# A change to a kernel

A Trainium2 kernel in raw Bass. Each change is traced through the code before it is run; then its result is given, and at the end why.

## The inputs

From the reference program:

~~~python
kernel_name = 'mk_cond_resid_d1_seqx_r2_3a38c0'
_drawn_inputs = setup_inputs
def setup_inputs(seed: int=0):
    np.random.seed(seed)
    _w = jnp.asarray
    def _rec_inputs():
        import jax
        import jax.numpy as jnp
        _rk = jax.random.key(seed)
        x = -0.0003929 + 0.9999 * jax.random.normal(jax.random.fold_in(_rk, 1), (8, 1024, 512), jnp.float32)
        _lenS = 1024 - jax.random.randint(jax.random.fold_in(_rk, 7), (8,), 0, max(1, 1024 // 4) + 1, jnp.int32)
        _lenS2 = 1024 - jax.random.randint(jax.random.fold_in(_rk, 8), (8,), 0, max(1, 1024 // 4) + 1, jnp.int32)
        itok_BxS_2_50255 = jax.random.randint(jax.random.fold_in(_rk, 11), (8, 1024), 2, 25128, jnp.int32)
        cond_1024 = -0.00920427 + 1.00102 * jax.random.normal(jax.random.fold_in(_rk, 12), (8, 512), jnp.float32)
        return (x, itok_BxS_2_50255, cond_1024)
    x, itok_BxS_2_50255, cond_1024 = _rec_inputs()
    def _L0_cond_setup():
        import jax, jax.numpy as jnp
        import numpy as np
        HASH_PRIME = 5099
        MIN_CAPACITY = 4
        key = jax.random.key(seed)
        ks = jax.random.split(key, 8)
        B, T, D, F, E = (8, 1024, 512, 1024, 16)
        return {'x': jax.random.normal(ks[0], (B, T, D), dtype=jnp.float32), 'token_ids': jax.random.randint(ks[1], (B, T), 0, 50257, dtype=jnp.int32), 'shift_state': jax.random.normal(ks[2], (B, D), dtype=jnp.float32), 'time_maa_k': jax.random.uniform(ks[3], (D,), dtype=jnp.float32), 'time_maa_r': jax.random.uniform(ks[4], (D,), dtype=jnp.float32), 'w_recept': jax.random.normal(ks[5], (D, D), dtype=jnp.float32) * 0.02, 'w_key': jax.random.normal(ks[6], (E, D, F), dtype=jnp.float32) * 0.02, 'w_value': jax.random.normal(ks[7], (E, F, D), dtype=jnp.float32) * 0.02}
    _L0_cond_all = _L0_cond_setup()
    _L0_cond_in = {k: v for k, v in _L0_cond_all.items() if k in ('time_maa_k', 'time_maa_r', 'w_recept', 'w_key', 'w_value')}
    del _L0_cond_all
    return {'x': x, 'itok_BxS_2_50255': itok_BxS_2_50255, 'cond_1024': cond_1024, 'L0_cond_time_maa_k': _L0_cond_in['time_maa_k'], 'L0_cond_time_maa_r': _L0_cond_in['time_maa_r'], 'L0_cond_w_recept': _L0_cond_in['w_recept'], 'L0_cond_w_key': _L0_cond_in['w_key'], 'L0_cond_w_value': _L0_cond_in['w_value']}
def setup_inputs(seed=0):
    import zlib
    import numpy as np
    out = dict(_drawn_inputs(seed))
    spreads = {}
    factors = {'cond_1024': 8.0, 'L0_cond_time_maa_r': 8.0, 'L0_cond_w_recept': 6.101}
    for name, (base, spread) in spreads.items():
        noise = np.random.default_rng([zlib.crc32(name.encode()), seed]).standard_normal(out[name].shape)
        drawn = base * np.exp(spread * noise) if base else spread * noise
        out[name] = jnp.asarray(drawn.astype(out[name].dtype))
    for name, factor in factors.items():
        out[name] = (out[name] * factor).astype(out[name].dtype)
    return out
~~~

## The kernel

This version passes the check below. Parts that the changes do not touch are left out, as marked.

~~~python
import math
from contextlib import ExitStack
import concourse.bass as bass
from concourse import mybir
F32 = mybir.dt.float32
F32R = mybir.dt.float32r
BF16 = mybir.dt.bfloat16
I32 = mybir.dt.int32
ALU = mybir.AluOpType
ACT = mybir.ActivationFunctionType
AX_X = mybir.AxisListType.X
HASH_PRIME = 5099
P = 128
RAW_SLOTS = 3
H_SLOTS = 3
X_SLOTS = 3
BLOCK = 32
MIX_SLOTS = 5
JB = 2
def moe_token_shift(nc, x, pairs, xs_t, ids, maa_k, maa_r, w_recept_t, w_key, w_value, out, gates):
    B, T = ids.shape
    E, D, F = w_key.shape
    N = B * T
    C = N // E
    J = N // P
    ST = C // P
    A = N // P
    G = N // C
    Q = P // BLOCK
    DQ = D // Q
    SB = C // BLOCK
    GB = T // C
    JG = J // JB
    KD, KF = D // P, F // P
    assert E & (E - 1) == 0 and E * C == N and T & (T - 1) == 0 and T % J == 0 and T % C == 0
    assert D == 512 and F == 2 * D and ST == KD == Q == 4 and KF == 8 and G == 16
    assert DQ == KD * BLOCK
    unhash = pow(HASH_PRIME, -1, E)
    CHUNK = F
    FPC = CHUNK // D
    NCH = KD + KF // FPC
    N_CONST = 8
    PE_COUNT, PE_DROP, PE_INVERT, PE_SPREAD = 12, 22, 41, 44
    DVE_ROUTE = (6, 8, 14, 16, 18, 19, 24, 25, 26, 28, 29, 30, 32, 33, 34, 36, 37, 42, 45)
    HALF = C // 2
    WARM = 8
    SIG_AFTER = [g * KD + min(5 + g, 2 * KD - 1) for g in range(G)]
    FIRST_XK = (60, 61, 62, 63)
    FIRST_KEY = (46, 49, 52, 55)
    with ExitStack() as ctx:
        def sb(name, shape, dt):
            return ctx.enter_context(nc.sbuf_tensor(name, shape, dt))
        def psum(name):
            return ctx.enter_context(nc.psum_tensor(name, [P, 512], F32))
        def sem(name):
            return ctx.enter_context(nc.semaphore(name))
        ident = sb("ident", [P, P], F32)
        maar = sb("maar", [P, KD], F32)
        keep_r = sb("keep_r", [P, KD], F32)
        maak = sb("maak", [P, KD], F32)
        sigmoid_table = sb("sigmoid_table", [P, 1], F32)
        mask = sb("mask", [P, A], F32)
        row_tok = sb("row_tok", [P, A], I32)
        row_pair = sb("row_pair", [P, E * SB], I32)
        raw = sb("raw", [P, RAW_SLOTS, CHUNK], F32)
        gate = sb("gate", [P, ST, D], F32)
        phase1_words = []
        with ExitStack() as phase1:
            def p1(name, shape, dt=F32):
                phase1_words.append(math.prod(shape[1:]))
                return phase1.enter_context(nc.sbuf_tensor(name, shape, dt))
# ... lines 72 to 75 left out
            mix = p1("mix", [P, MIX_SLOTS, C])
            xr_hi = p1("xr_hi", [P, 2, KD, C], F32R)
            xr_lo = p1("xr_lo", [P, 2, KD, C], F32R)
        pair_odd = sb("pair_odd", [P, SB, 2 * DQ], F32)
        wv_hi = sb("wv_hi", [P, KF, D], F32R)
        wv_lo = sb("wv_lo", [P, KF, D], F32R)
        hid = sb("hid", [P, H_SLOTS, C], F32)
        h_hi = sb("h_hi", [P, KF, C], F32R)
        h_lo = sb("h_lo", [P, KF, C], F32R)
        sb("phase1_rest", [P, sum(phase1_words) - 4 * KF * C - H_SLOTS * C - SB * 2 * DQ], F32)
        with ExitStack() as routing:
            def rt(name, shape, dt=F32):
                return routing.enter_context(nc.sbuf_tensor(name, shape, dt))
# ... lines 89 to 96 left out
            totals = rt("totals", [P, E], BF16)
            drop_total = rt("drop_total", [P, 1], BF16)
            index_b = rt("index_b", [P, P, JB], BF16)
            index_j = rt("index_j", [P, J], BF16)
            oh_b = rt("oh_b", [P, JG, P, JB], BF16)
            oh_a = rt("oh_a", [P, JG, A, JB], BF16)
            oh_aw = rt("oh_aw", [P, JG, 2, A, JB], BF16)
            b_b = rt("b_b", [P, J], BF16)
            a_b = rt("a_b", [P, J], BF16)
            wide = {name: rt(name, [P, J], dt) for name, dt in (
                ("id_i", I32), ("id_low", I32), ("id_low_b", BF16), ("e_i", I32), ("e_f", F32),
                ("slot_keep", F32), ("within", F32), ("keep", F32), ("drop", F32), ("drop_cum", F32),
                ("drop_rank", F32), ("slot_drop", F32), ("slot_diff", F32), ("slot_i", I32),
# ... lines 110 to 113 left out
            empty = rt("empty", [P, E])
            empty_incl = rt("empty_incl", [P, E])
            empty_excl = rt("empty_excl", [P, E])
            lane = rt("lane", [P, 1])
            slot_pos = rt("slot_pos", [P, ST])
            select = rt("select", [P, Q, Q, BLOCK])
            lane_i = rt("lane_i", [P, 1], I32)
            quarter_i = rt("quarter_i", [P, 1], I32)
            quarter = rt("quarter", [P, 1])
            tok_j = rt("tok_j", [P, A])
            tok_f = rt("tok_f", [P, A])
            zeros = rt("zeros", [P, P + C], BF16)
        id_i = wide["id_i"][:, :]
        wk_hi = sb("wk_hi", [P, KD, F], F32R)
        wk_lo = sb("wk_lo", [P, KD, F], F32R)
        xrow = sb("xrow", [P, ST, D], F32)
        pair_even = sb("pair_even", [P, SB, 2 * DQ], F32)
        prev_t = sb("prev_t", [P, 2, C], F32)
        cur_t = sb("cur_t", [P, 2, C], F32)
        xk_hi = sb("xk_hi", [P, KD, C], F32R)
        xk_lo = sb("xk_lo", [P, KD, C], F32R)
        pair = [pair_even, pair_odd]
        group_gate = [gate, wr_raw]
        acc = [psum(f"acc{i}") for i in range(4)]
        rt_bank = psum("rt_bank")
        count_ps = rt_bank[:, 0:2 * E]
        drop_ps = rt_bank[:, 2 * E:2 * E + 1]
        inv_ps = rt_bank[:, P:P + 2 * A]
        tok_ps = rt_bank[:, 2 * P:2 * P + Q * A]
        s_ids = sem("s_ids")
        s_maak = sem("s_maak")
        s_wrec = [sem(f"s_wrec{k}") for k in range(KD)]
# ... lines 146 to 156 left out
        s_xg = [sem(f"s_xg{b}") for b in range(X_SLOTS)]
        s_store = [sem(f"s_store{b}") for b in range(2)]
        s_cur = [sem(f"s_cur{t}") for t in range(ST)]
        s_pair = [sem(f"s_pair{b}") for b in range(2)]
        s_gat = [sem(f"s_gat{t}") for t in range(ST)]
        s_scat = [sem(f"s_scat{t}") for t in range(ST)]
        s_zero = sem("s_zero")
        s_ident = sem("s_ident")
        s_table = sem("s_table")
        s_const = sem("s_const")
        s_index = sem("s_index")
        s_route = sem("s_route")
        s_totals = sem("s_totals")
        s_drops = sem("s_drops")
        s_count = sem("s_count")
        s_oh = sem("s_oh")
        s_inv = sem("s_inv")
        s_tok = sem("s_tok")
        s_spread = sem("s_spread")
        s_rows = sem("s_rows")
        s_wrhi = sem("s_wrhi")
        s_wrlo = sem("s_wrlo")
        s_hi_right = sem("s_hi_right")
        s_mix = sem("s_mix")
# ... lines 181 to 186 left out
        s_block = sem("s_block")
# ... lines 188 to 201 left out
        def _(sp):
            def load_group(g, k):
                first = g * C + g // GB
                rows = slice(k * P, (k + 1) * P)
                if g == 0 and k == 0:
                    sp.dma_start(xT[:, 0, 0, 1 + HALF:1 + C], xs_t[rows, 1 + HALF:1 + C]).then_inc(
                        s_x[0][0], 16)
                else:
                    sp.dma_start(xT[:, g % X_SLOTS, k, :],
                                 xs_t[rows, first:first + 1 + C]).then_inc(s_x[g % X_SLOTS][k], 16)
            def load_whole_group(g):
                sp.wait_ge(s_mix, KD * (g - X_SLOTS + 1))
                first = g * C + g // GB
                sp.dma_start(xT[:, g % X_SLOTS, :, :],
                             xs_t[:, first:first + 1 + C].rearrange("(k p) n -> p k n", p=P)).then_inc(
                                 s_xg[g % X_SLOTS], 16)
            def store_gates(g):
                sp.wait_ge(s_sig, (g + 1) * ST)
                sp.dma_start(gates[g * C:(g + 1) * C, :].rearrange("(t p) d -> p t d", p=P),
                             group_gate[g % 2][:, :, :]).then_inc(s_store[g % 2], 16)
            key = w_key.rearrange("e (k p) f -> e k p f", p=P)
            value = w_value.rearrange("e (c i p) d -> e c p i d", p=P, i=FPC)
            def load_weight(n):
                e, c = divmod(n, NCH)
                if n >= RAW_SLOTS:
                    sp.wait_ge(s_wlo, n - RAW_SLOTS + 1)
                slot = raw[:, n % RAW_SLOTS, :]
                if c < KD:
                    sp.dma_start(slot, key[e, c]).then_inc(s_raw[n % RAW_SLOTS], 16)
                else:
                    sp.dma_start(slot.rearrange("p (i d) -> p i d", i=FPC),
                                 value[e, c - KD]).then_inc(s_raw[n % RAW_SLOTS], 16)
            def load_w_recept(k):
                sp.dma_start(wr_raw[:, k, :], w_recept_t[k * P:(k + 1) * P, :]).then_inc(s_wrec[k], 16)
            sp.dma_start(xT[:, 0, 0, 0:1 + HALF], xs_t[0:P, 0:1 + HALF]).then_inc(s_x_left, 16)
            load_w_recept(0)
            load_group(0, 0)
            for k in range(1, KD):
                load_group(0, k)
                load_w_recept(k)
            for k in range(KD):
                load_group(1, k)
            sp.dma_start(id_i, ids.rearrange("b (q j) -> (b q) j", j=J)).then_inc(s_ids, 16)
            sp.dma_start(maak[:, :], maa_k[:, :]).then_inc(s_maak, 16)
            for k in range(KD):
                load_group(2, k)
            for g in range(G):
                if g == 3:
                    for n in range(RAW_SLOTS):
                        load_weight(n)
                if g + X_SLOTS < G:
                    load_whole_group(g + X_SLOTS)
                for c in range(KD):
                    if FIRST_KEY[c] // KD == g:
                        load_weight(RAW_SLOTS + c)
                store_gates(g)
            for n in range(RAW_SLOTS + KD, E * NCH):
                load_weight(n)
        @block.gpsimd
        def _(pool):
            small_ints = {"allow_small_or_imprecise_dtypes": True}
            pool.memset(ident[:, :], 0.0).then_inc(s_zero, 1)
            pool.wait_ge(s_zero, 1)
            pool.affine_select(out=ident[:, :], in_=ident[:, :], compare_op=ALU.not_equal, fill=1.0,
                               base=0, pattern=[[-1, P]], channel_multiplier=1).then_inc(s_ident, 1)
            pool.iota(residue[:, :], [[unhash, E]], base=0, channel_multiplier=0).then_inc(s_table, 1)
            pool.wait_ge(s_maar, 16)
            pool.tensor_scalar(keep_r[:, :], maar[:, :], -1.0, 1.0, ALU.mult, ALU.add).then_inc(s_keep, 1)
            pool.wait_ge(s_mix_left, 1)
            pool.tensor_copy(xr_hi[:, 0, 0, 0:HALF], mix[:, 0, 0:HALF]).then_inc(s_hi_left, 1)
            pool.wait_ge(s_mix, 1)
            pool.tensor_copy(xr_hi[:, 0, 0, HALF:C], mix[:, 0, HALF:C]).then_inc(s_hi_right, 1)
            pool.memset(segment[:, :, :], 1.0).then_inc(s_zero, 1)
            pool.wait_ge(s_zero, 2)
            pool.memset(segment[:, :, 0:1], 0.0).then_inc(s_table, 1)
            pool.memset(tri[:, :], 1.0).then_inc(s_zero, 1)
            pool.memset(ones[:, :], 1.0).then_inc(s_const, 1)
            pool.wait_ge(s_zero, 3)
            pool.affine_select(out=tri[:, :], in_=tri[:, :], compare_op=ALU.is_gt, fill=0.0,
                               base=0, pattern=[[1, P]], channel_multiplier=-1).then_inc(s_const, 1)
            pool.iota(slot_base[:, :], [[C, E]], base=-1, channel_multiplier=0,
                      **small_ints).then_inc(s_const, 1)
            pool.memset(wide["ones_j"][:, :], 1.0).then_inc(s_const, 1)
            pool.iota(lane[:, :], [[0, 1]], base=0, channel_multiplier=1,
                      **small_ints).then_inc(s_const, 1)
            pool.iota(lane_i[:, :], [[0, 1]], base=0, channel_multiplier=1).then_inc(s_const, 1)
            pool.iota(slot_pos[:, :], [[P, ST]], base=0, channel_multiplier=1,
                      **small_ints).then_inc(s_const, 1)
            pool.iota(index_j[:, :], [[1, J]], base=0, channel_multiplier=0,
                      **small_ints).then_inc(s_const, 1)
            pool.iota(index_b[:, :, :], [[1, P], [0, JB]], base=0, channel_multiplier=0,
                      **small_ints).then_inc(s_index, 1)
            def gather(table, e, t, rows, dst, s):
                a = e * ST + t
                pool.indirect_dma_start(dst, None, table,
                                        bass.IndirectOffsetOnAxis(rows[:, a:a + 1], 0)).then_inc(s, 16)
            def gather_cur(e, t):
                if e > 0:
                    pool.wait_ge(s_scat[t], 16 * e)
                gather(x, e, t, row_tok, xrow[:, t, :], s_cur[t])
            def gather_gate(e, t):
                if e > 0:
                    pool.wait_ge(s_res, (e - 1) * ST + t + 1)
                gather(gates, e, t, row_tok, gate[:, t, :], s_gat[t])
            def gather_pairs(e):
                if e >= 2:
                    pool.wait_ge(s_block, 2 * KD * (e - 1))
                for i in range(SB):
                    a = e * SB + i
                    pool.indirect_dma_start(pair[e % 2][:, i, :], None, pairs,
                                            bass.IndirectOffsetOnAxis(row_pair[:, a:a + 1], 0)).then_inc(
                                                s_pair[e % 2], 16)
            def scatter(e, t):
                a = e * ST + t
                pool.wait_ge(s_res, e * ST + t + 1)
                pool.indirect_dma_start(out, bass.IndirectOffsetOnAxis(row_tok[:, a:a + 1], 0),
                                        xrow[:, t, :], None).then_inc(s_scat[t], 16)
            pool.wait_ge(s_rows, 1)
            gather_pairs(0)
            for t in range(ST):
                gather_cur(0, t)
            pool.wait_ge(s_mix, G * KD)
            gather_pairs(1)
            for b in range(2):
                pool.wait_ge(s_store[b], 16 * (G // 2))
            for t in range(ST):
                gather_gate(0, t)
            for e in range(E):
                if e + 2 < E:
                    gather_pairs(e + 2)
                for t in range(ST):
                    scatter(e, t)
                    if e + 1 < E:
# ... lines 335 to 343 left out
        def weight_dst(n, key, value):
            c = n % NCH
            return key[:, c, :] if c < KD else value[:, (c - KD) * FPC:(c - KD + 1) * FPC, :].rearrange(
                "p i d -> p (i d)")
        @block.scalar
        def _(act):
# ... lines 350 to 362 left out
            def split_xr(n):
                g, k = divmod(n, KD)
                act.wait_ge(s_mix, n + 1)
                if g >= 2:
                    act.wait_ge(s_R, ST * (g - 1))
                act.copy(xr_hi[:, g % 2, k, :], mix[:, n % MIX_SLOTS, :]).then_inc(s_rhi, 1)
            def sigmoids(g):
                for t in range(ST):
                    act.wait_ge(s_R, g * ST + t + 1)
                    if g == 1 and t == 0:
                        act.wait_ge(s_wrlo, KD)
                    if g > 1:
                        act.wait_ge(s_store[g % 2], 16 * (g // 2))
                    act.activation(group_gate[g % 2][:, t, :], acc[t][:, :], ACT.Sigmoid).then_inc(s_sig, 1)
            def split_weight(n):
                e, c = divmod(n, NCH)
                act.wait_ge(s_raw[n % RAW_SLOTS], 16 * (n // RAW_SLOTS + 1))
                if n == 0:
                    act.wait_ge(s_rows, 1)
                if e > 0 and c == 0:
                    act.wait_ge(s_U, KF * e)
                if n == KD:
                    act.wait_ge(s_store[1], 16 * (G // 2))
                if e > 0 and c == KD:
                    act.wait_ge(s_D, ST * e)
                act.copy(weight_dst(n, wk_hi, wv_hi), raw[:, n % RAW_SLOTS, :]).then_inc(s_whi, 1)
            def split_xk(e, k):
                act.wait_ge(s_xk, e * KD + k + 1)
                if e > 0:
                    act.wait_ge(s_U, KF * e)
                act.copy(xk_hi[:, k, :], prev_t[:, k % 2, :]).then_inc(s_xhi, 1)
            def relu(n):
                act.wait_ge(s_U, n + 1)
                if n >= H_SLOTS:
                    act.wait_ge(s_hlo, n - H_SLOTS + 1)
                act.activation(hid[:, n % H_SLOTS, :], acc[n % 4][:, :], ACT.Relu).then_inc(s_relu, 1)
            def split_hidden(n):
                act.wait_ge(s_sq, n + 1)
                act.copy(h_hi[:, n % KF, :], hid[:, n % H_SLOTS, :]).then_inc(s_hhi, 1)
            def split_w_recept(k):
                act.wait_ge(s_wrec[k], 16)
                act.copy(wr_hi[:, k, :], wr_raw[:, k, :]).then_inc(s_wrhi, 1)
# ... lines 405 to 444 left out
        def _(dve):
            steps = [0]
            v = {name: t[:, :] for name, t in wide.items()}
            def step(ins, read_next=True):
                steps[0] += 1
                ins.then_inc(s_route, 1)
                if read_next:
                    dve.wait_ge(s_route, steps[0])
            def over_j(w):
                return w[:, :].unsqueeze(2).to_broadcast([P, w.shape[1], J])
            def over(w, n):
                return w.unsqueeze(1).to_broadcast([P, n, w.shape[1]])
            def by_group(w, n):
                return w.rearrange("p (g i) -> p g i", i=JB).unsqueeze(2).to_broadcast(
                    [P, w.shape[1] // JB, n, JB])
            def each_group(w, n):
                return w.unsqueeze(1).to_broadcast([P, n, w.shape[1], JB])
            def by_slots(w):
                return w[:, :, :].rearrange("p e j -> p j e")
            def routing():
# ... lines 465 to 473 left out
                dve.wait_ge(s_table, 2)
                dve.wait_ge(s_const, N_CONST)
                step(dve.tensor_tensor_scan(cum[:, :, :].rearrange("p e j -> p (e j)"),
                                            segment[:, :, :].rearrange("p e j -> p (e j)"),
# ... lines 478 to 526 left out
                for q in range(4):
                    js = slice(q * J // 4, (q + 1) * J // 4)
                    gs = slice(q * JG // 4, (q + 1) * JG // 4)
                    step(dve.tensor_tensor(oh_b[:, gs, :, :], by_group(b_b[:, js], P),
                                           each_group(index_b[:, :, :], JG // 4), ALU.is_equal), q == 3)
                    yield
                step(dve.tensor_tensor(oh_a[:, :, :, :], by_group(a_b[:, :], A),
                                       each_group(index_b[:, 0:A, :], JG), ALU.is_equal))
                yield
                step(dve.tensor_scalar(oh_aw[:, :, 0, :, :], oh_a[:, :, :, :], lane[:, 0:1], None,
                                       ALU.mult), False)
                yield
                dve.tensor_tensor(oh_aw[:, :, 1, :, :], oh_a[:, :, :, :], by_group(index_j[:, :], A),
                                  ALU.mult).then_inc(s_oh, 1)
                step(dve.tensor_tensor(mask[:, :].rearrange("p (e t) -> p e t", t=ST),
                                       slot_pos[:, :].unsqueeze(1).to_broadcast([P, E, ST]),
                                       filled[:, :].unsqueeze(2).to_broadcast([P, E, ST]), ALU.is_lt),
                     False)
                yield
                dve.wait_ge(s_ident, 1)
                step(dve.tensor_copy(select[:, :, :, :],
                                     ident[:, :].rearrange("p (b r) -> p b r", b=Q).unsqueeze(2)
                                     .to_broadcast([P, Q, Q, BLOCK])), False)
                dve.wait_ge(s_inv, 1)
                step(dve.tensor_copy(tok_j[:, :], inv_ps[:, A:2 * A]))
                dve.scalar_tensor_tensor(tok_f[:, :], inv_ps[:, 0:A], float(J), tok_j[:, :],
                                         ALU.mult, ALU.add).then_inc(s_tok, 1)
                dve.wait_ge(s_tok, 1)
                step(dve.tensor_copy(row_tok[:, :], tok_f[:, :]))
                step(dve.tensor_scalar(quarter_i[:, :], lane_i[:, :], BLOCK.bit_length() - 1, None,
                                       ALU.logical_shift_right))
                step(dve.tensor_copy(quarter[:, :], quarter_i[:, :]))
                yield
                dve.wait_ge(s_spread, 1)
                dve.tensor_scalar(row_pair[:, :].rearrange("p (a b) -> p b a", b=Q),
                                  tok_ps[:, :].rearrange("p (b a) -> p b a", b=Q), float(Q),
                                  quarter[:, 0:1], ALU.mult, ALU.add).then_inc(s_rows, 1)
                yield
            def mix_left():
                slot = mix[:, 0, 0:HALF]
                before, here = xT[:, 0, 0, 0:HALF], xT[:, 0, 0, 1:1 + HALF]
                factor = maar[:, 0:1]
                dve.wait_ge(s_x_left, 16)
                dve.tensor_tensor(slot, before, here, ALU.subtract).then_inc(s_left, 1)
                dve.wait_ge(s_left, 1)
                dve.wait_ge(s_maar, 16)
                dve.scalar_tensor_tensor(slot, slot, factor, here, ALU.mult, ALU.add).then_inc(s_mix_left, 1)
            def split_left():
                dve.wait_ge(s_hi_left, 1)
                dve.tensor_tensor(xr_lo[:, 0, 0, 0:HALF], mix[:, 0, 0:HALF],
                                  xr_hi[:, 0, 0, 0:HALF].bitcast(F32), ALU.subtract).then_inc(s_lo_left, 1)
            def mix_xr(n):
                g, k = divmod(n, KD)
                first = HALF if n == 0 else 0
                slot = mix[:, n % MIX_SLOTS, first:C]
                dve.wait_ge(s_term, n + 1)
                dve.scalar_tensor_tensor(slot, xT[:, g % X_SLOTS, k, first:C], maar[:, k:k + 1],
                                         slot, ALU.mult, ALU.add).then_inc(s_mix, 1)
            def split_xr(n):
                g, k = divmod(n, KD)
                first = HALF if n == 0 else 0
                if n == 0:
                    dve.wait_ge(s_hi_right, 1)
                else:
                    dve.wait_ge(s_rhi, n)
                dve.tensor_tensor(xr_lo[:, g % 2, k, first:C], mix[:, n % MIX_SLOTS, first:C],
                                  xr_hi[:, g % 2, k, first:C].bitcast(F32),
                                  ALU.subtract).then_inc(s_rlo, 1)
            def split_weight(n):
                dve.wait_ge(s_whi, n + 1)
                dve.tensor_tensor(weight_dst(n, wk_lo, wv_lo), raw[:, n % RAW_SLOTS, :],
                                  weight_dst(n, wk_hi, wv_hi).bitcast(F32), ALU.subtract).then_inc(s_wlo, 1)
            def mix_xk(e, c):
                n = e * KD + c
                prev, cur = prev_t[:, c % 2, :], cur_t[:, c % 2, :]
                if c == 0:
                    dve.wait_ge(s_pair[e % 2], 16 * SB * (e // 2 + 1))
                if n >= 2:
                    dve.wait_ge(s_xlo, n - 1)
                for half, dst in enumerate((prev, cur)):
                    first = half * DQ + c * BLOCK
                    dve.transpose(dst.rearrange("p (s r) -> p s r", r=BLOCK),
                                  pair[e % 2][:, :, first:first + BLOCK]).then_inc(s_block, 1)
                dve.wait_ge(s_block, 2 * n + 2)
                dve.tensor_tensor(prev, prev, cur, ALU.subtract).then_inc(s_xdiff, 1)
                dve.wait_ge(s_xdiff, n + 1)
                dve.scalar_tensor_tensor(prev, prev, maak[:, c:c + 1], cur,
                                         ALU.mult, ALU.add).then_inc(s_xk, 1)
            def split_xk(e, k):
                dve.wait_ge(s_xhi, e * KD + k + 1)
                dve.tensor_tensor(xk_lo[:, k, :], prev_t[:, k % 2, :], xk_hi[:, k, :].bitcast(F32),
                                  ALU.subtract).then_inc(s_xlo, 1)
            def square(n):
                dve.wait_ge(s_relu, n + 1)
                h = hid[:, n % H_SLOTS, :]
                dve.tensor_tensor(h, h, h, ALU.mult).then_inc(s_sq, 1)
            def split_hidden(n):
                dve.wait_ge(s_hhi, n + 1)
                dve.tensor_tensor(h_lo[:, n % KF, :], hid[:, n % H_SLOTS, :],
                                  h_hi[:, n % KF, :].bitcast(F32), ALU.subtract).then_inc(s_hlo, 1)
            def result(e, t):
                n = e * ST + t
                dve.wait_ge(s_D, n + 1)
                dve.wait_ge(s_gat[t], 16 * (e + 1))
                dve.wait_ge(s_cur[t], 16 * (e + 1))
                dve.scalar_tensor_tensor(gate[:, t, :], acc[t][:, :], mask[:, n:n + 1], gate[:, t, :],
                                         ALU.mult, ALU.mult).then_inc(s_y, 1)
                dve.wait_ge(s_y, n + 1)
                dve.tensor_tensor(xrow[:, t, :], gate[:, t, :], xrow[:, t, :], ALU.add).then_inc(s_res, 1)
            def split_w_recept(k):
                dve.wait_ge(s_wrhi, k + 1)
                dve.tensor_tensor(wr_lo[:, k, :], wr_raw[:, k, :], wr_hi[:, k, :].bitcast(F32),
                                  ALU.subtract).then_inc(s_wrlo, 1)
# ... lines 640 to 708 left out
        def _(pe):
            def triple(bank, hi, lo, m_hi, m_lo, first, last):
                pe.matmul(bank[:, :], hi, m_hi, start=first, stop=False)
                pe.matmul(bank[:, :], hi, m_lo, start=False, stop=False)
                return pe.matmul(bank[:, :], lo, m_hi, start=False, stop=last)
            def warm():
                pe.wait_ge(s_zeros, 1)
                for i in range(WARM):
                    pe.matmul(rt_bank[:, :], zeros[:, 0:P], zeros[:, P:P + C], start=True, stop=True)
            def first_pass(k, tiles, stationary, moving, first=False):
                for t in tiles:
                    pe.matmul(acc[t][:, :], stationary[:, 0, k, t * P:(t + 1) * P], moving[:, k, :],
                              start=first, stop=False)
# ... lines 722 to 735 left out
            def receptance_passes(k):
                pe.wait_ge(s_wrhi, k + 1)
                pe.wait_ge(s_rhi, k)
                first_pass(k, range(ST), xr_hi, wr_hi)
                pe.wait_ge(s_rlo, k + 1)
                first_pass(k, range(ST), xr_lo, wr_hi)
                pe.wait_ge(s_wrlo, k + 1)
                first_pass(k, range(ST), xr_hi, wr_lo)
            def receptance(g, k):
                pe.wait_ge(s_rlo, g * KD + k + 1)
                if g == 0:
                    pe.wait_ge(s_wrlo, k + 1)
                for t in range(ST):
                    if g > 0 and k == 0:
                        pe.wait_ge(s_sig, (g - 1) * ST + t + 1)
                    rows = slice(t * P, (t + 1) * P)
                    mm = triple(acc[t], xr_hi[:, g % 2, k, rows], xr_lo[:, g % 2, k, rows],
                                wr_hi[:, k, :], wr_lo[:, k, :], k == 0, k == KD - 1)
                    if k == KD - 1:
                        mm.then_inc(s_R, 1)
            def count():
                pe.wait_ge(s_totals, 1)
                pe.matmul(count_ps[:, 0:E], tri[:, :], totals[:, :], start=True, stop=True)
                pe.matmul(count_ps[:, E:2 * E], ones[:, :], totals[:, :], start=True,
                          stop=True).then_inc(s_count, 1)
            def count_drops():
                pe.wait_ge(s_drops, 1)
                pe.matmul(drop_ps[:, 0:1], tri[:, :], drop_total[:, :], start=True,
                          stop=True).then_inc(s_count, 1)
            def invert():
                pe.wait_ge(s_oh, 1)
                for j in range(J):
                    jg, i = divmod(j, JB)
                    mm = pe.matmul(inv_ps[:, 0:2 * A], oh_b[:, jg, :, i],
                                   oh_aw[:, jg, :, :, i].rearrange("p h a -> p (h a)"),
                                   start=(j == 0), stop=(j == J - 1))
                mm.then_inc(s_inv, 1)
            def spread():
                pe.wait_ge(s_tok, 1)
                for b in range(Q):
                    mm = pe.matmul(tok_ps[:, b * A:(b + 1) * A],
                                   select[:, b, :, :].rearrange("p q r -> p (q r)"), tok_f[:, :],
                                   start=True, stop=True)
                mm.then_inc(s_spread, 1)
            def up(e, m):
                n = e * KF + m
                if m >= 4:
                    pe.wait_ge(s_relu, n - 3)
                elif e == 0:
                    pe.wait_ge(s_sig, (G - 1) * ST + m + 1)
                else:
                    pe.wait_ge(s_y, (e - 1) * ST + m + 1)
                cols = slice(m * P, (m + 1) * P)
                for k in range(KD):
                    if m == 0:
                        pe.wait_ge(s_wlo, e * NCH + k + 1)
                        pe.wait_ge(s_xlo, e * KD + k + 1)
                    mm = triple(acc[m % 4], wk_hi[:, k, cols], wk_lo[:, k, cols], xk_hi[:, k, :],
                                xk_lo[:, k, :], k == 0, k == KD - 1)
                mm.then_inc(s_U, 1)
            def down(e, t):
                pe.wait_ge(s_relu, e * KF + 5 + t)
                rows = slice(t * P, (t + 1) * P)
                for k in range(KF):
                    if t == 0:
                        if k % FPC == 0:
                            pe.wait_ge(s_wlo, e * NCH + KD + k // FPC + 1)
                        pe.wait_ge(s_hlo, e * KF + k + 1)
                    mm = triple(acc[t], h_hi[:, k, rows], h_lo[:, k, rows], wv_hi[:, k, :], wv_lo[:, k, :],
                                k == 0, k == KF - 1)
                mm.then_inc(s_D, 1)
            warm()
            for g in range(G):
                for k in range(KD):
                    if g == 0 and k == 0:
                        receptance_left()
                    elif g == 0 and k < KD - 1:
                        receptance_passes(k)
                    else:
                        receptance(g, k)
                    for part, at in ((count, PE_COUNT), (count_drops, PE_DROP),
                                     (invert, PE_INVERT), (spread, PE_SPREAD)):
                        if g * KD + k == at:
                            part()
            for e in range(E):
# ... lines 821 to 824 left out
def kernel(**inputs):
# ... lines 826 to 832 left out
    B, T, D = x.shape
    E, _, F = w_key.shape
    xs = _np.concatenate([cond[:, None, :], x], axis=1)
    q, c, r = P // BLOCK, D // P, BLOCK
    arrays = {
        "x": _np.ascontiguousarray(x).reshape(B * T, D),
        "pairs": _np.stack([xs[:, :-1].reshape(B, T, q, D // q), x.reshape(B, T, q, D // q)],
                           axis=3).reshape(B * T * q, 2 * D // q),
        "xs_t": _np.ascontiguousarray(xs.reshape(B * (T + 1), D).T),
        "token_ids": _np.ascontiguousarray(inputs["itok_BxS_2_50255"]),
        "time_maa_k": _np.ascontiguousarray(
            _np.asarray(inputs["L0_cond_time_maa_k"]).reshape(q, c, r).transpose(0, 2, 1)).reshape(P, c),
        "time_maa_r": _np.ascontiguousarray(
            _np.asarray(inputs["L0_cond_time_maa_r"]).reshape(c, P).T),
# ... lines 847 to 852 left out
    args = [nc.dram_tensor(name, a.shape, _mybir.dt.from_np(a.dtype), kind="ExternalInput").ap()
            for name, a in arrays.items()]
    out = nc.dram_tensor("out", (B * T, D), _mybir.dt.float32, kind="ExternalOutput").ap()
    gates = nc.dram_tensor("gates", (B * T, D), _mybir.dt.float32, kind="Internal").ap()
# ... lines 857 to 860 left out
~~~

## The check

Each version is built for the chip and then run in the instruction-level simulator with its race detector on. The run must end, and the outputs must be finite and agree with the reference within bounds. A version can fail by a data race, a semaphore race, a deadlock, NaN or inf, wrong values, a read of memory that it has not written, or a refusal by the build. The simulator fills memory that was never written with NaN and refuses most reads of bytes that still belong to an earlier tile. The race detector takes semaphore waits and drains, with what follows from them, as order. Queue order serves between TensorE's matmuls and transposes, except in the row-tile case below; on another engine it does not order a compute instruction's write after an earlier compute instruction's read, whatever the distance. It also counts as data races, when nothing orders them, two engines on one PSUM bank and 32-partition quadrant, reads included; two matmuls from different row tiles of one tiling mode into one bank and quadrant; and two Pool instructions in which different Q7 cores both read or both write the same 16 partitions, the cores being counted from each operand's start partition. A wait on an engine's compute instruction covers its earlier compute instructions. Most reads of SBUF or PSUM bytes last written under another tensor's name are refused, padding included.

## Change 1, to the kernel above

~~~diff
--- before.py
+++ after.py
@@ -39,13 +39,17 @@
     CHUNK = F
     FPC = CHUNK // D
     NCH = KD + KF // FPC
-    N_CONST = 8
-    PE_COUNT, PE_DROP, PE_INVERT, PE_SPREAD = 12, 22, 41, 44
-    DVE_ROUTE = (6, 8, 14, 16, 18, 19, 24, 25, 26, 28, 29, 30, 32, 33, 34, 36, 37, 42, 45)
+    N_CONST = 6
+    EXP_BASE = 63
+    TOKEN_SHIFT = 23 - (J.bit_length() - 1)
+    TOKEN_BASE = EXP_BASE * J
+    PE_COUNT, PE_DROP, PE_INVERT = 12, 22, 40
+    DVE_ROUTE = (6, 8, 14, 16, 18, 19, 24, 25, 26, 28, 29, 30, 32, 33, 34, 36, 41)
     HALF = C // 2
     WARM = 8
     SIG_AFTER = [g * KD + min(5 + g, 2 * KD - 1) for g in range(G)]
     FIRST_XK = (60, 61, 62, 63)
+    LAY_OUT_FIRST = 12
     FIRST_KEY = (46, 49, 52, 55)
     with ExitStack() as ctx:
         def sb(name, shape, dt):
@@ -54,14 +58,12 @@
             return ctx.enter_context(nc.psum_tensor(name, [P, 512], F32))
         def sem(name):
             return ctx.enter_context(nc.semaphore(name))
-        ident = sb("ident", [P, P], F32)
         maar = sb("maar", [P, KD], F32)
         keep_r = sb("keep_r", [P, KD], F32)
         maak = sb("maak", [P, KD], F32)
         sigmoid_table = sb("sigmoid_table", [P, 1], F32)
         mask = sb("mask", [P, A], F32)
         row_tok = sb("row_tok", [P, A], I32)
-        row_pair = sb("row_pair", [P, E * SB], I32)
         raw = sb("raw", [P, RAW_SLOTS, CHUNK], F32)
         gate = sb("gate", [P, ST, D], F32)
         phase1_words = []
@@ -76,7 +78,7 @@
             mix = p1("mix", [P, MIX_SLOTS, C])
             xr_hi = p1("xr_hi", [P, 2, KD, C], F32R)
             xr_lo = p1("xr_lo", [P, 2, KD, C], F32R)
-        pair_odd = sb("pair_odd", [P, SB, 2 * DQ], F32)
+        rows_next = sb("rows_next", [P, ST, 2 * D], F32)
         wv_hi = sb("wv_hi", [P, KF, D], F32R)
         wv_lo = sb("wv_lo", [P, KF, D], F32R)
         hid = sb("hid", [P, H_SLOTS, C], F32)
@@ -97,10 +99,11 @@
             totals = rt("totals", [P, E], BF16)
             drop_total = rt("drop_total", [P, 1], BF16)
             index_b = rt("index_b", [P, P, JB], BF16)
-            index_j = rt("index_j", [P, J], BF16)
+            token_bits = rt("token_bits", [P, J], I32)
+            token_b = rt("token_b", [P, J], BF16)
             oh_b = rt("oh_b", [P, JG, P, JB], BF16)
             oh_a = rt("oh_a", [P, JG, A, JB], BF16)
-            oh_aw = rt("oh_aw", [P, JG, 2, A, JB], BF16)
+            oh_aw = rt("oh_aw", [P, JG, A, JB], BF16)
             b_b = rt("b_b", [P, J], BF16)
             a_b = rt("a_b", [P, J], BF16)
             wide = {name: rt(name, [P, J], dt) for name, dt in (
@@ -114,32 +117,28 @@
             empty = rt("empty", [P, E])
             empty_incl = rt("empty_incl", [P, E])
             empty_excl = rt("empty_excl", [P, E])
-            lane = rt("lane", [P, 1])
             slot_pos = rt("slot_pos", [P, ST])
-            select = rt("select", [P, Q, Q, BLOCK])
-            lane_i = rt("lane_i", [P, 1], I32)
-            quarter_i = rt("quarter_i", [P, 1], I32)
-            quarter = rt("quarter", [P, 1])
-            tok_j = rt("tok_j", [P, A])
-            tok_f = rt("tok_f", [P, A])
+            tok_i = rt("tok_i", [P, A], I32)
             zeros = rt("zeros", [P, P + C], BF16)
         id_i = wide["id_i"][:, :]
         wk_hi = sb("wk_hi", [P, KD, F], F32R)
         wk_lo = sb("wk_lo", [P, KD, F], F32R)
         xrow = sb("xrow", [P, ST, D], F32)
-        pair_even = sb("pair_even", [P, SB, 2 * DQ], F32)
+        pair = sb("pair", [P, SB, 2 * DQ], F32)
         prev_t = sb("prev_t", [P, 2, C], F32)
         cur_t = sb("cur_t", [P, 2, C], F32)
+        with ExitStack() as first:
+            rows_first = first.enter_context(nc.sbuf_tensor("rows_first", [P, ST, 2 * D], F32))
         xk_hi = sb("xk_hi", [P, KD, C], F32R)
         xk_lo = sb("xk_lo", [P, KD, C], F32R)
-        pair = [pair_even, pair_odd]
+        def token_rows(e):
+            return rows_first if e == 0 else rows_next
         group_gate = [gate, wr_raw]
         acc = [psum(f"acc{i}") for i in range(4)]
         rt_bank = psum("rt_bank")
         count_ps = rt_bank[:, 0:2 * E]
         drop_ps = rt_bank[:, 2 * E:2 * E + 1]
-        inv_ps = rt_bank[:, P:P + 2 * A]
-        tok_ps = rt_bank[:, 2 * P:2 * P + Q * A]
+        inv_ps = rt_bank[:, P:P + A]
         s_ids = sem("s_ids")
         s_maak = sem("s_maak")
         s_wrec = [sem(f"s_wrec{k}") for k in range(KD)]
@@ -157,11 +156,11 @@
         s_xg = [sem(f"s_xg{b}") for b in range(X_SLOTS)]
         s_store = [sem(f"s_store{b}") for b in range(2)]
         s_cur = [sem(f"s_cur{t}") for t in range(ST)]
-        s_pair = [sem(f"s_pair{b}") for b in range(2)]
+        s_fetch = [sem(f"s_fetch{t}") for t in range(ST)]
+        s_pair = sem("s_pair")
         s_gat = [sem(f"s_gat{t}") for t in range(ST)]
         s_scat = [sem(f"s_scat{t}") for t in range(ST)]
         s_zero = sem("s_zero")
-        s_ident = sem("s_ident")
         s_table = sem("s_table")
         s_const = sem("s_const")
         s_index = sem("s_index")
@@ -171,8 +170,6 @@
         s_count = sem("s_count")
         s_oh = sem("s_oh")
         s_inv = sem("s_inv")
-        s_tok = sem("s_tok")
-        s_spread = sem("s_spread")
         s_rows = sem("s_rows")
         s_wrhi = sem("s_wrhi")
         s_wrlo = sem("s_wrlo")
@@ -233,6 +230,16 @@
                                  value[e, c - KD]).then_inc(s_raw[n % RAW_SLOTS], 16)
             def load_w_recept(k):
                 sp.dma_start(wr_raw[:, k, :], w_recept_t[k * P:(k + 1) * P, :]).then_inc(s_wrec[k], 16)
+            def lay_out(e):
+                if e > 0:
+                    sp.wait_ge(s_block, 2 * KD * e)
+                for t in range(ST):
+                    sp.wait_ge(s_fetch[t], 16 * (e + 1))
+                for b in range(Q):
+                    for q in range(Q):
+                        sp.dma_start(pair[q * BLOCK:(q + 1) * BLOCK, b:SB:Q, :],
+                                     token_rows(e)[b * BLOCK:(b + 1) * BLOCK, :,
+                                                   q * 2 * DQ:(q + 1) * 2 * DQ]).then_inc(s_pair, 16)
             sp.dma_start(xT[:, 0, 0, 0:1 + HALF], xs_t[0:P, 0:1 + HALF]).then_inc(s_x_left, 16)
             load_w_recept(0)
             load_group(0, 0)
@@ -254,16 +261,18 @@
                 for c in range(KD):
                     if FIRST_KEY[c] // KD == g:
                         load_weight(RAW_SLOTS + c)
+                if g == LAY_OUT_FIRST:
+                    lay_out(0)
                 store_gates(g)
+            lay_out(1)
             for n in range(RAW_SLOTS + KD, E * NCH):
+                if n % NCH == RAW_SLOTS + 2 and n > NCH:
+                    if n // NCH + 1 < E:
+                        lay_out(n // NCH + 1)
                 load_weight(n)
         @block.gpsimd
         def _(pool):
             small_ints = {"allow_small_or_imprecise_dtypes": True}
-            pool.memset(ident[:, :], 0.0).then_inc(s_zero, 1)
-            pool.wait_ge(s_zero, 1)
-            pool.affine_select(out=ident[:, :], in_=ident[:, :], compare_op=ALU.not_equal, fill=1.0,
-                               base=0, pattern=[[-1, P]], channel_multiplier=1).then_inc(s_ident, 1)
             pool.iota(residue[:, :], [[unhash, E]], base=0, channel_multiplier=0).then_inc(s_table, 1)
             pool.wait_ge(s_maar, 16)
             pool.tensor_scalar(keep_r[:, :], maar[:, :], -1.0, 1.0, ALU.mult, ALU.add).then_inc(s_keep, 1)
@@ -272,23 +281,20 @@
             pool.wait_ge(s_mix, 1)
             pool.tensor_copy(xr_hi[:, 0, 0, HALF:C], mix[:, 0, HALF:C]).then_inc(s_hi_right, 1)
             pool.memset(segment[:, :, :], 1.0).then_inc(s_zero, 1)
-            pool.wait_ge(s_zero, 2)
+            pool.wait_ge(s_zero, 1)
             pool.memset(segment[:, :, 0:1], 0.0).then_inc(s_table, 1)
             pool.memset(tri[:, :], 1.0).then_inc(s_zero, 1)
             pool.memset(ones[:, :], 1.0).then_inc(s_const, 1)
-            pool.wait_ge(s_zero, 3)
+            pool.wait_ge(s_zero, 2)
             pool.affine_select(out=tri[:, :], in_=tri[:, :], compare_op=ALU.is_gt, fill=0.0,
                                base=0, pattern=[[1, P]], channel_multiplier=-1).then_inc(s_const, 1)
             pool.iota(slot_base[:, :], [[C, E]], base=-1, channel_multiplier=0,
                       **small_ints).then_inc(s_const, 1)
             pool.memset(wide["ones_j"][:, :], 1.0).then_inc(s_const, 1)
-            pool.iota(lane[:, :], [[0, 1]], base=0, channel_multiplier=1,
-                      **small_ints).then_inc(s_const, 1)
-            pool.iota(lane_i[:, :], [[0, 1]], base=0, channel_multiplier=1).then_inc(s_const, 1)
             pool.iota(slot_pos[:, :], [[P, ST]], base=0, channel_multiplier=1,
                       **small_ints).then_inc(s_const, 1)
-            pool.iota(index_j[:, :], [[1, J]], base=0, channel_multiplier=0,
-                      **small_ints).then_inc(s_const, 1)
+            pool.iota(token_bits[:, :], [[1, J]], base=TOKEN_BASE,
+                      channel_multiplier=J).then_inc(s_const, 1)
             pool.iota(index_b[:, :, :], [[1, P], [0, JB]], base=0, channel_multiplier=0,
                       **small_ints).then_inc(s_index, 1)
             def gather(table, e, t, rows, dst, s):
@@ -303,32 +309,30 @@
                 if e > 0:
                     pool.wait_ge(s_res, (e - 1) * ST + t + 1)
                 gather(gates, e, t, row_tok, gate[:, t, :], s_gat[t])
-            def gather_pairs(e):
-                if e >= 2:
-                    pool.wait_ge(s_block, 2 * KD * (e - 1))
-                for i in range(SB):
-                    a = e * SB + i
-                    pool.indirect_dma_start(pair[e % 2][:, i, :], None, pairs,
-                                            bass.IndirectOffsetOnAxis(row_pair[:, a:a + 1], 0)).then_inc(
-                                                s_pair[e % 2], 16)
+            def gather_rows(e):
+                if e == 1:
+                    pool.wait_ge(s_mix, G * KD)
+                if e > 0:
+                    pool.wait_ge(s_pair, 16 * SB * e)
+                for t in range(ST):
+                    gather(pairs, e, t, row_tok, token_rows(e)[:, t, :], s_fetch[t])
             def scatter(e, t):
                 a = e * ST + t
                 pool.wait_ge(s_res, e * ST + t + 1)
                 pool.indirect_dma_start(out, bass.IndirectOffsetOnAxis(row_tok[:, a:a + 1], 0),
                                         xrow[:, t, :], None).then_inc(s_scat[t], 16)
             pool.wait_ge(s_rows, 1)
-            gather_pairs(0)
+            gather_rows(0)
             for t in range(ST):
                 gather_cur(0, t)
-            pool.wait_ge(s_mix, G * KD)
-            gather_pairs(1)
+            gather_rows(1)
             for b in range(2):
                 pool.wait_ge(s_store[b], 16 * (G // 2))
             for t in range(ST):
                 gather_gate(0, t)
             for e in range(E):
                 if e + 2 < E:
-                    gather_pairs(e + 2)
+                    gather_rows(e + 2)
                 for t in range(ST):
                     scatter(e, t)
                     if e + 1 < E:
@@ -533,34 +537,20 @@
                 step(dve.tensor_tensor(oh_a[:, :, :, :], by_group(a_b[:, :], A),
                                        each_group(index_b[:, 0:A, :], JG), ALU.is_equal))
                 yield
-                step(dve.tensor_scalar(oh_aw[:, :, 0, :, :], oh_a[:, :, :, :], lane[:, 0:1], None,
-                                       ALU.mult), False)
-                yield
-                dve.tensor_tensor(oh_aw[:, :, 1, :, :], oh_a[:, :, :, :], by_group(index_j[:, :], A),
+                step(dve.tensor_scalar(token_bits[:, :], token_bits[:, :], TOKEN_SHIFT, None,
+                                       ALU.logical_shift_left))
+                step(dve.tensor_copy(token_b[:, :], token_bits[:, :].bitcast(F32)))
+                dve.tensor_tensor(oh_aw[:, :, :, :], oh_a[:, :, :, :], by_group(token_b[:, :], A),
                                   ALU.mult).then_inc(s_oh, 1)
                 step(dve.tensor_tensor(mask[:, :].rearrange("p (e t) -> p e t", t=ST),
                                        slot_pos[:, :].unsqueeze(1).to_broadcast([P, E, ST]),
                                        filled[:, :].unsqueeze(2).to_broadcast([P, E, ST]), ALU.is_lt),
                      False)
                 yield
-                dve.wait_ge(s_ident, 1)
-                step(dve.tensor_copy(select[:, :, :, :],
-                                     ident[:, :].rearrange("p (b r) -> p b r", b=Q).unsqueeze(2)
-                                     .to_broadcast([P, Q, Q, BLOCK])), False)
                 dve.wait_ge(s_inv, 1)
-                step(dve.tensor_copy(tok_j[:, :], inv_ps[:, A:2 * A]))
-                dve.scalar_tensor_tensor(tok_f[:, :], inv_ps[:, 0:A], float(J), tok_j[:, :],
-                                         ALU.mult, ALU.add).then_inc(s_tok, 1)
-                dve.wait_ge(s_tok, 1)
-                step(dve.tensor_copy(row_tok[:, :], tok_f[:, :]))
-                step(dve.tensor_scalar(quarter_i[:, :], lane_i[:, :], BLOCK.bit_length() - 1, None,
+                step(dve.tensor_scalar(tok_i[:, :], inv_ps[:, :].bitcast(I32), TOKEN_SHIFT, None,
                                        ALU.logical_shift_right))
-                step(dve.tensor_copy(quarter[:, :], quarter_i[:, :]))
-                yield
-                dve.wait_ge(s_spread, 1)
-                dve.tensor_scalar(row_pair[:, :].rearrange("p (a b) -> p b a", b=Q),
-                                  tok_ps[:, :].rearrange("p (b a) -> p b a", b=Q), float(Q),
-                                  quarter[:, 0:1], ALU.mult, ALU.add).then_inc(s_rows, 1)
+                dve.tensor_scalar(row_tok[:, :], tok_i[:, :], -TOKEN_BASE, None, ALU.add).then_inc(s_rows, 1)
                 yield
             def mix_left():
                 slot = mix[:, 0, 0:HALF]
@@ -600,13 +590,13 @@
                 n = e * KD + c
                 prev, cur = prev_t[:, c % 2, :], cur_t[:, c % 2, :]
                 if c == 0:
-                    dve.wait_ge(s_pair[e % 2], 16 * SB * (e // 2 + 1))
+                    dve.wait_ge(s_pair, 16 * SB * (e + 1))
                 if n >= 2:
                     dve.wait_ge(s_xlo, n - 1)
                 for half, dst in enumerate((prev, cur)):
                     first = half * DQ + c * BLOCK
                     dve.transpose(dst.rearrange("p (s r) -> p s r", r=BLOCK),
-                                  pair[e % 2][:, :, first:first + BLOCK]).then_inc(s_block, 1)
+                                  pair[:, :, first:first + BLOCK]).then_inc(s_block, 1)
                 dve.wait_ge(s_block, 2 * n + 2)
                 dve.tensor_tensor(prev, prev, cur, ALU.subtract).then_inc(s_xdiff, 1)
                 dve.wait_ge(s_xdiff, n + 1)
@@ -766,17 +756,9 @@
                 pe.wait_ge(s_oh, 1)
                 for j in range(J):
                     jg, i = divmod(j, JB)
-                    mm = pe.matmul(inv_ps[:, 0:2 * A], oh_b[:, jg, :, i],
-                                   oh_aw[:, jg, :, :, i].rearrange("p h a -> p (h a)"),
+                    mm = pe.matmul(inv_ps[:, :], oh_b[:, jg, :, i], oh_aw[:, jg, :, i],
                                    start=(j == 0), stop=(j == J - 1))
                 mm.then_inc(s_inv, 1)
-            def spread():
-                pe.wait_ge(s_tok, 1)
-                for b in range(Q):
-                    mm = pe.matmul(tok_ps[:, b * A:(b + 1) * A],
-                                   select[:, b, :, :].rearrange("p q r -> p (q r)"), tok_f[:, :],
-                                   start=True, stop=True)
-                mm.then_inc(s_spread, 1)
             def up(e, m):
                 n = e * KF + m
                 if m >= 4:
@@ -814,7 +796,7 @@
                     else:
                         receptance(g, k)
                     for part, at in ((count, PE_COUNT), (count_drops, PE_DROP),
-                                     (invert, PE_INVERT), (spread, PE_SPREAD)):
+                                     (invert, PE_INVERT)):
                         if g * KD + k == at:
                             part()
             for e in range(E):
@@ -837,7 +819,7 @@
     arrays = {
         "x": _np.ascontiguousarray(x).reshape(B * T, D),
         "pairs": _np.stack([xs[:, :-1].reshape(B, T, q, D // q), x.reshape(B, T, q, D // q)],
-                           axis=3).reshape(B * T * q, 2 * D // q),
+                           axis=3).reshape(B * T, 2 * D),
         "xs_t": _np.ascontiguousarray(xs.reshape(B * (T + 1), D).T),
         "token_ids": _np.ascontiguousarray(inputs["itok_BxS_2_50255"]),
         "time_maa_k": _np.ascontiguousarray(
~~~

### Trace

1. Hunks in order.
   - Constants: `N_CONST` goes from 8 to 6. `TOKEN_SHIFT` and `TOKEN_BASE` are new, `PE_INVERT` is 40, `PE_SPREAD` goes, and `DVE_ROUTE` has 17 entries.
   - SBUF: `ident` and `row_pair` go. `rows_next` replaces `pair_odd`, and `pair` replaces `pair_even`. `rows_first` sits in a closed stack before `xk_hi`.
   - Routing tensors: `token_bits`, `token_b` and `tok_i` arrive; `oh_aw` halves; `select` and the lane tensors go.
   - PSUM: `inv_ps` is A wide and `tok_ps` goes.
   - Semaphores: four `s_fetch` and one `s_pair` arrive; `s_ident`, `s_tok` and `s_spread` go.
   - SP gains `lay_out`; Pool swaps `gather_pairs` for `gather_rows`.
   - DVE encodes tokens as float bits; `mix_xk` reads one `pair`; `spread` goes; the host `pairs` becomes [8192, 1024].

2. Pool constants. `s_const` increments now come from ones, tri, slot_base, ones_j, slot_pos and token_bits: six, equal to `N_CONST`. `s_zero` gets one from the segment memset (wait 1) and one from tri (wait 2). `s_table` still gets two. `ident` fed only `select` among the printed lines, and the `s_ident` wait goes with it. No printed wait is left without an increment.

3. Does the token encoding survive bf16 and the matmul? J = 64, so the shift is 23 − 6 = 17 and the base is 63·64 = 4032.
   - The iota gives 4032 + 64p + j, from 4032 to 12223. Shifted by 17 the maximum is about 1.602e9, below 2^31, so the sign bit is clear.
   - The exponent field is 63 + p, from 63 to 190: normal and finite. The mantissa's top six bits are j, which fit bf16's seven, so the `tensor_copy` is exact.
   - The product with a 0/1 one-hot is exact. Each slot gets one token, as the old sum `lane*J + j` also needed, and zeros add nothing in fp32.
   - `inv_ps` read as I32 and shifted right by 17 returns 4032 + token. The Trainium skill's page on DVE scalar operands and raw-bit mode says shifts act on raw 32-bit lanes with raw immediates.
   - Subtracting 4032 stays far below 2^24. Token = 64p + j matches `ids.rearrange("b (q j) -> (b q) j")`.

   The values hold.

4. Order within the new DVE steps. The shift and the copy each go through `step` with its wait, and `oh_a` was waited on too. `oh_aw` increments `s_oh`; PE waits on it. `tok_i` is a waited step, then `row_tok` increments `s_rows`. `by_group(token_b, A)` is [128, 32, 64, 2], equal to `oh_aw`. The matmul takes [128,128] against [128,64] into 64 columns. A PSUM read by DVE in I32 is legal. PE's last write to `rt_bank` is `invert`, and DVE waits `s_inv`, so no bank conflict follows.

5. Does the yield count match? Two yields were removed, and 19 − 2 = 17. Counted from the end, tok is at 41, oh_aw with mask at 36, oh_a at 34. PE's `invert` at 40 follows 36, and DVE's wait at 41 follows PE 40. The old pairs (42 after 41, 45 after 44) had the same distance. The DVE driver loop is left out; the printed lines show no cycle.

6. Layout. A host row is q·256 + half·128 + d. `lay_out` sends source partition 32b+r, tile t, columns of q, to partition 32q+r, index `b:16:4`, i.e. i = 4t+b. Old `row_pair` column 4a+b on partition 32q+r was 4·tok[32b+r, a] + q. The two agree. Destination and source are both [32, 4, 256], with partitions in dim 0 alone. The gather destination [128, 1024] fits the table row.

7. Does `rows_first` clash with its alias? It is 4·1024·4 = 16 KiB, exactly `xk_hi` plus `xk_lo` (8 KiB each). Its writer is `gather_rows(0)`, its reader `lay_out(0)` after `s_fetch[t] >= 16`. `xk_hi` is first written by ACT after `s_xk`, which DVE raises after `dve.wait_ge(s_pair, 16 * SB * (e + 1))` = 256. Sixteen DMAs of 16 make 256, so all reads have landed. `xk_lo` follows `s_xhi`. Each name is written before it is read.

8. Routing bytes under `rows_first`, `pair` or `xrow`: Pool waits `s_rows`, raised by the last printed DVE routing instruction. That covers earlier DVE work, and through `s_inv` PE's reads of `zeros`, `oh_b` and `oh_aw`. Pool's constants were consumed through `s_const`. `pair` is written only after `s_fetch`, hence later still.

9. `rows_next` is 4096 words, like `pair_odd`, so the padding `SB * 2 * DQ` still fits. Its first write waits `s_mix >= 64`, as before. For e = 2 it waits `s_pair >= 512`, which is `lay_out(1)` complete; for e = 15, 3840, which is `lay_out(14)`. Reuse is ordered.

10. Can `s_pair` fill from mixed DMAs? The DMA page of the Trainium skill warns that two in flight on one semaphore can satisfy a wait early. `lay_out(e)` starts after `s_block >= 8e`, raised by transposes that follow DVE's full wait at 256e. So increments of e never mix with those of e−1. The same wait protects `pair` from overwriting. `s_fetch[t]` for e+1 follows `s_pair`, which follows the SP wait on e; no mix there either.

11. Does SP stall in a cycle? At g = 12, before `lay_out(0)`, it has needed `s_mix` 52 and `s_wlo` 2, and every load through group 15 is issued. The gather depends on `s_rows`, from step 41. DVE's first `mix_xk`, near 60, needs only that. `store_gates(12)` merely comes later.
   - `lay_out(1)` follows `store_gates(15)` and needs `s_block` 8 and `s_fetch` 32. Weights 0 to 6 are already issued. Weight 7 needs `s_wlo` 5, whose split waits for all odd stores, after the first mixes.

12. Middle and last trips. In `range(7, 128)` the condition n % 8 == 5 and n > 8 first holds at n = 13, giving `lay_out(2)` with `s_block` 16. `mix_xk(1,3)` needs `split_xk(1,1)`, which needs `s_U` 8. Neither needs weight 13, a value chunk of expert 1 used in `down(1)`. Pool's `gather_rows(3)` waits 768 before `scatter(1)`, while `lay_out(2)` needs only `gather_rows(2)`, already issued, and `s_wlo` 10 through load 12. At n = 117 comes `lay_out(15)`; n = 125 is guarded. All sixteen occur. The unseen ACT and DVE interleaving could still matter if a value split came before the mix, which the printed waits do not suggest.

13. Space falls: `ident`, `row_pair`, `select` and half of `oh_aw` go, and the 16 KiB buffers replace equals. Semaphores: five in, five out.

14. Weighing. No fault was followed to an end. The riskiest new access is the write to `rows_first` over bytes later named `xk_hi`, closed by DVE's `s_pair` wait of 256 ahead of `s_xk`. The residual risk is a stall between SP's `lay_out` and left-out engine loops. The forecast is a pass.

Verdict before the run: it passes the check (chance of passing: 84 in 100).

### Result

The version passed the check.

## Why change 1 passed

A near version failed with a semaphore race:

~~~text
SemaphoreRace: Pool (I-766) increments semaphore 139:s_fetch0 from 16 to 32 and is not ordered after SP (I-130)'s wait for it >= 16, which can be met by Pool (I-741) (incremented it to 16) and also by this update: on hardware the wait may pass after either.
~~~

From that version to this one:

~~~diff
--- before.py
+++ after.py
@@ -313,5 +313,5 @@
                 if e == 1:
                     pool.wait_ge(s_mix, G * KD)
-                elif e > 1:
+                if e > 0:
                     pool.wait_ge(s_pair, 16 * SB * e)
                 for t in range(ST):
~~~

The change could most easily have broken in `gather_rows(1)`. It writes `rows_next`, while `gather_rows(0)` writes `rows_first`, so no buffer conflict asks for a wait between them. Both increment the same `s_fetch[t]`, though, and SP's `lay_out(0)` waits there for `16 * (e + 1)` = 16. `if e > 0: pool.wait_ge(s_pair, 16 * SB * e)` makes Pool wait for 256 at e = 1. Only the sixteen DMAs of `lay_out(0)` can bring that, and SP issues them after all four `s_fetch` waits. So the increment from 16 to 32 follows the wait for 16.

The near version has `elif e > 1:`, so e = 1 waits only for `s_mix`, which says nothing about SP's `s_fetch` waits in `lay_out(0)` or about the increments of `gather_rows(0)` that they count. The message names the result: Pool (I-766) takes `s_fetch0` from 16 to 32, unordered after SP (I-130)'s wait. I-741 is then likely `gather_rows(0)` at t = 0, and I-766 `gather_rows(1)` at t = 0.

The deciding rule is that a DMA's increment which a `>=` wait for other DMAs' increments did not count must be ordered after that wait or after the increments it counted; the message reports the missing order after the wait. The Trainium skill's DMA page gives the hardware ground: two DMAs in flight on one semaphore can fill a count before the first has landed. A premature read of `rows_first` on a chip was not run.

The trace in hindsight. Step 10 decided it: "`s_fetch[t]` for e+1 follows `s_pair`, which follows the SP wait on e" is the order the near version lacks at e = 1. Step 9 names only `s_mix >= 64` for the first write of `rows_next`, leaving the 256 wait out.

Step 12 is false in "`lay_out(2)` needs only `gather_rows(2)`, already issued, and `s_wlo` 10": `lay_out(2)` also waits for `s_block` 16, as that step says earlier, and so for `mix_xk(1,3)` and `s_U` 8. No cycle results. Step 11's "needs only that" is too narrow as well: the first `mix_xk` waits for `s_pair` 256, so also for `lay_out(0)`, which SP reaches only after the `s_sig` 48 of `store_gates(11)`.

Steps 5, 11 and 12 leaned on left-out DVE and ACT loops; the pass settles the stall feared in step 14 for the simulator only. Step 14 ranked the `rows_first` alias above the `s_fetch` reuse.

To carry over. When successive rounds of DMAs share a semaphore but write different buffers, check at the first reuse that the later round waits for something that follows the consumer's wait on the earlier count, or the increments which that wait counted; separate buffers do not supply that order.
